# A change to a kernel

A Trainium2 kernel in raw Bass. Each change is traced through the code before it is run; then its result is given, and at the end why.

## The inputs

From the reference program:

~~~python
kernel_name = 'mk_sandwich_d1_jaxref_r4_ac2704'
_drawn_inputs = setup_inputs
def setup_inputs(seed: int=0):
    np.random.seed(seed)
    _w = jnp.asarray
    def _L0_attn_setup():
        import jax, jax.numpy as jnp
        import numpy as np
        DIM = 256
        HEADS = 16
        EPS = 1e-12
        key = jax.random.key(seed)
        ks = jax.random.split(key, 6)
        b, n, dim, h = (2, 512, DIM, HEADS)
        x = jax.random.normal(ks[0], (b, n, dim), dtype=jnp.float32)
        w_qkv = jax.random.normal(ks[1], (3 * dim, dim), dtype=jnp.float32) / np.sqrt(dim)
        w_out = jax.random.normal(ks[2], (dim, dim), dtype=jnp.float32) / np.sqrt(dim)
        b_out = jax.random.normal(ks[3], (dim,), dtype=jnp.float32) * 0.02
        norm_g = jnp.ones((1, h, 1, 1), dtype=jnp.float32)
        norm_b = jnp.zeros((1, h, 1, 1), dtype=jnp.float32)
        return {'x': x, 'w_qkv': w_qkv, 'w_out': w_out, 'b_out': b_out, 'norm_g': norm_g, 'norm_b': norm_b}
    _L0_attn_in = _L0_attn_setup()
    def _L0_ffn_setup():
        import jax, jax.numpy as jnp
        import numpy as np
        B, SEQ, DIM = (2, 1024, 256)
        E, S = (8, 128)
        HID = 4 * DIM
        SCALE = DIM ** 0.5
        def rmsnorm(x, gamma):
            n = jnp.linalg.norm(x, axis=-1, keepdims=True)
            return x / jnp.maximum(n, 1e-12) * SCALE * gamma
        key = jax.random.key(seed)
        ks = jax.random.split(key, 4)
        w_init = lambda k, shape: jax.random.normal(k, shape, dtype=jnp.float32) * 0.02
        return {'x': jax.random.normal(ks[0], (B, SEQ, DIM), dtype=jnp.float32), 'norm_gamma': jnp.ones((DIM,), jnp.float32), 'slot_norm_gamma': jnp.ones((DIM,), jnp.float32), 'slot_embeds': jax.random.normal(ks[1], (E, S, DIM), dtype=jnp.float32), 'w1': w_init(ks[2], (E, DIM, HID)), 'b1': jnp.zeros((E, HID), jnp.float32), 'w2': w_init(ks[3], (E, HID, DIM)), 'b2': jnp.zeros((E, DIM), jnp.float32)}
    _L0_ffn_in = _L0_ffn_setup()
    _d = {'L0_attn_x': _L0_attn_in['x'], 'L0_attn_w_qkv': _L0_attn_in['w_qkv'], 'L0_attn_w_out': _L0_attn_in['w_out'], 'L0_attn_b_out': _L0_attn_in['b_out'], 'L0_attn_norm_g': _L0_attn_in['norm_g'], 'L0_attn_norm_b': _L0_attn_in['norm_b'], 'L0_ffn_norm_gamma': _L0_ffn_in['norm_gamma'], 'L0_ffn_slot_norm_gamma': _L0_ffn_in['slot_norm_gamma'], 'L0_ffn_slot_embeds': _L0_ffn_in['slot_embeds'], 'L0_ffn_w1': _L0_ffn_in['w1'], 'L0_ffn_b1': _L0_ffn_in['b1'], 'L0_ffn_w2': _L0_ffn_in['w2'], 'L0_ffn_b2': _L0_ffn_in['b2']}
    _x0 = _d['L0_attn_x']
    _d['L0_attn_x'] = jax.random.normal(jax.random.fold_in(jax.random.key(seed), 1), (8, 512, 256), dtype=_x0.dtype)
    del _x0
    return _d
def setup_inputs(seed=0):
    import zlib
    import numpy as np
    out = dict(_drawn_inputs(seed))
    spreads = {'L0_attn_norm_g': (1.0, 0.2),
     'L0_attn_norm_b': (0.0, 0.1),
     'L0_ffn_norm_gamma': (1.0, 0.2),
     'L0_ffn_slot_norm_gamma': (1.0, 0.2),
     'L0_ffn_b1': (0.0, 0.1),
     'L0_ffn_b2': (0.0, 0.1)}
    factors = {'L0_attn_b_out': 4.533}
    for name, (base, spread) in spreads.items():
        noise = np.random.default_rng([zlib.crc32(name.encode()), seed]).standard_normal(out[name].shape)
        drawn = base * np.exp(spread * noise) if base else spread * noise
        out[name] = jnp.asarray(drawn.astype(out[name].dtype))
    for name, factor in factors.items():
        out[name] = (out[name] * factor).astype(out[name].dtype)
    return out
~~~

## The kernel

This version passes the check below. Parts that the changes do not touch are left out, as marked.

~~~python
from contextlib import ExitStack
import concourse.bass as bass
from concourse import mybir
from concourse.bass import ds
F32 = mybir.dt.float32
F32R = mybir.dt.float32r
ALU = mybir.AluOpType
ACT = mybir.ActivationFunctionType
AX = mybir.AxisListType
def attention_then_soft_moe(nc, x, wqkv_t, wout_t, bout, norm_g, norm_b, gamma, slot_gamma,
                            slots_in, w1, b1, w2, b2, identity, head_mask, head_pick, out):
    P = 128
    B, N, D = x.shape
    E, _, HID = w1.shape
    S = slots_in.shape[1]
    NT = N // P
    KD = D // P
    KH = HID // P
    HALVES = 2
    EH = E // HALVES
    BH = B // HALVES
    HALF = BH * S
    DZ = D + 2
    HPT = head_pick.shape[1]
# ... lines 25 to 28 left out
    GROUPS = KH // 2
# ... lines 30 to 42 left out
    with ExitStack() as ctx:
# ... lines 44 to 56 left out
        w2_mean = sb("w2_mean", [P, KH])
# ... lines 58 to 61 left out
        b1_sb = sb("b1_sb", [P, E * KH])
# ... lines 63 to 69 left out
        w2_raw = stage[:, KD * HID:].rearrange("p (k d) -> p k d", k=KH)
        both = ctx.enter_context(ExitStack())
# ... lines 72 to 84 left out
        with ExitStack() as scope:
            sb = sb_in(scope)
            at = 0
            def of_stage(*dims):
                nonlocal at
                size = dims[0] * dims[1]
                at += size
                return stage[:, at - size:at].rearrange("p (a b) -> p a b", a=dims[0])
# ... lines 93 to 147 left out
        with ExitStack() as scope:
# ... lines 149 to 152 left out
            w2_r = sb("w2_r", [P, 2, KH, D], F32R)
# ... lines 154 to 156 left out
            sl_sum = sb("sl_sum", [P, 4, HALF])
# ... lines 158 to 174 left out
        bank = [ctx.enter_context(nc.psum_tensor(f"bank{i}", [P, 512], F32)) for i in range(8)]
# ... lines 176 to 287 left out
        sl_split = sem("sl_split")
        h_in_psum = sem("h_in_psum")
        h_act = sem("h_act")
        h_hi = sem("h_hi")
        h_split = sem("h_split")
        eo_steps = sem("eo_steps")
        w1_summed = sem("w1_summed")
        sl_summed = sem("sl_summed")
# ... lines 296 to 306 left out
        w2_summed = sem("w2_summed")
        w2_centred = sem("w2_centred")
        b2_summed = sem("b2_summed")
        b2_centred = sem("b2_centred")
        mix_squared = sem("mix_squared")
        mix_rooted = sem("mix_rooted")
        mix_inverted = sem("mix_inverted")
        out_ready = sem("out_ready")
        end_mixed = sem("end_mixed")
        end_squared = sem("end_squared")
        end_rooted = sem("end_rooted")
        end_inverted = sem("end_inverted")
        end_ready = sem("end_ready")
        end_stored = sem("end_stored")
        N_CONSTS = 7
        N_BIAS = 2
        N_WARM = 11
        PAIRS = B // 2
        FIRST_SUM_AT, FIRST_MEAN_AT = (5, 6), 7
        FIRST_BIAS_AT = 8
        SECOND_SHIFT = [[], [0], [1, 2], [3], [4, 5], [6], [7], []]
        SECOND_EXP = [[], [0], [1], [2, 3], [4], [5], [6], [7]]
        BEGUN = 3
# ... lines 330 to 336 stand in the diff
            eng.wait_ge(snT_ready, KD * HALVES)
        def last_front_finished(eng):
            eng.wait_ge(heads_in_psum, B)
            eng.wait_ge(xn_split, B)
        def symmetric(b):
            return not isinstance(b, int) or b >= THIRD
        def sums_through(b, odd, it):
            if isinstance(b, int):
                return b + 1 if b < 2 else 2 + (b - 1) // 2
            return it + 3
        def is_batch(b, n):
            return isinstance(b, int) and b == n
        def xnT_bank(b, k):
            return bank[6 + k] if is_batch(b, 1) else bank[k]
        def heads_bank(b):
            return bank[4] if is_batch(b, 0) else bank[2]
        def neg_logits(b, m):
            return neg_lt0[:, m // 2, m % 2, :] if is_batch(b, 0) else neg_lt[:, m, :]
        def dispatch(b, m):
            return disp0[:, m % RING // 2, m % 2, :] if is_batch(b, 0) else disp[:, m % RING, :]
        def dispatch_cols(b, m):
            return [(neg_max0 if is_batch(b, 0) else neg_max)[:, m:m + 1],
                    (z_disp0 if is_batch(b, 0) else z_disp)[:, m:m + 1],
                    (rz_disp0 if is_batch(b, 0) else rz_disp)[:, m:m + 1]]
# ... lines 361 to 365 left out
        def experts_finished(eng):
            eng.wait_ge(eo_steps, E * HALVES * KH * BH)
            eng.wait_ge(eo_ready, E * HALVES * BH)
        def alone(eng):
            eng.nop(nofuse=True)
# ... lines 371 to 381 left out
        ALL_PRODUCTS = HALVES * KH + (E - 1) * GROUPS * PRODUCTS
        def products_through(e, g, n):
            return HALVES * KH + (e - 1) * (GROUPS * PRODUCTS) + g * PRODUCTS + n
        def tiles_through(e, g, i):
            return e * (HALVES * KH) + g * TILES + i
# ... lines 387 to 394 left out
        def right_through(e, n):
            return 2 + (e - 1) * 5 + n
# ... lines 397 to 400 left out
        def slots_raw(e, k, f):
            return slots_eo[:, ds(e * HALVES + f, 1), k * HALF:(k + 1) * HALF].rearrange("p a n -> p (a n)")
        def slot_source(e, n):
            return [None, None, sl_sum[:, 0], sl_sum[:, 3], sl_sum[:, 1], sl_sum[:, 2], slots_raw(e, 1, 1)][n]
        def w1_block(k, m, g):
            at = (m * GROUPS + g) * P
            return w1_raw[:, k, at:at + P]
# ... lines 408 to 411 left out
        def left_free(eng, e, g):
            if not is_batch(e, 1) or g:
                eng.wait_ge(h_in_psum, products_through(e, g - 1, 0))
        def right_free(eng, e, n):
            if is_batch(e, 1):
                eng.wait_ge(h_in_psum, KH if n < 2 else HALVES * KH)
            else:
                eng.wait_ge(h_in_psum, products_through(e - 1, GROUPS - 1, ORDER.index(n) + 1))
        def hidden_bank(e, i):
            if is_batch(e, 0):
# ... lines 422 to 425 left out
        def rest_of_eo(eng, b, u, h):
# ... lines 427 to 429 left out
            alone(eng)
# ... lines 431 to 437 left out
        def _(sp):
# ... lines 439 to 467 left out
            with sp.Fori(4, B) as b:
                sp.wait_ge(x_loaded, 16 * (b - 1))
                alone(sp)
# ... lines 471 to 485 left out
            def load_w2(e):
                sp.dma_start(w2_raw, w2_v[:, ds(e * KH, KH), :]).then_inc(w_loaded[1], 16)
# ... lines 488 to 549 left out
            for t in range(NT):
                sp.wait_ge(end_ready, t + 1)
                at = (B - 1) * NT + t
                sp.dma_start(out_v[:, at:at + 1, :], mix[:, 1, t:t + 1, :]).then_inc(end_stored, 16)
# ... lines 554 to 560 left out
        def _(pool):
# ... lines 562 to 573 left out
            def normalise_dispatch(b, m):
                pool.wait_ge(disp_inv, b * E + m + 1)
                alone(pool)
                nc.gpsimd.tensor_scalar(dispatch(b, m), dispatch(b, m), dispatch_cols(b, m)[2], 1.0,
                                        ALU.mult, ALU.mult).then_inc(disp_normed, 1)
            def rest_of_y(b, k):
                pool.wait_ge(y_hi, b * KD + k + 1)
                alone(pool)
                cols = slice(k * P, (k + 1) * P)
                nc.gpsimd.tensor_tensor(y_r[:, 1, :, cols], y_of(b)[:, :, cols], y_r[:, 0, :, cols].bitcast(F32),
                                        ALU.subtract).then_inc(y_split, 1)
            def centre_out_rows(j):
                pool.wait_ge(w2_summed, j + 1)
                nc.gpsimd.tensor_scalar(w2_raw[:, j, :], w2_raw[:, j, :], w2_mean[:, j:j + 1], None, ALU.subtract)\
                    .then_inc(w2_centred, 1)
            def weights_of(b, centre=False):
                for m in range(E):
                    if m in (4, 6):
                        rest_of_y(b, m // 2 - 2)
                    normalise_dispatch(b, m)
                    if centre and (b, m) in OUT_ROW_AT:
                        centre_out_rows(OUT_ROW_AT.index((b, m)))
            weights_of(0)
            with pool.Fori(1, B - 3) as b:
# ... lines 598 to 621 stand in the diff
                    pool.wait_ge(w_split[0], fills_through(e, g - 2, 2))
                s2, s3, s4 = [w1_sum[:, g % 2, n, :] for n in range(3)]
                at = (e - 1) * (4 * GROUPS) + 4 * g
                alone(pool)
                nc.gpsimd.tensor_tensor(s3, w1_block(0, 0, g), w1_block(0, 1, g), ALU.subtract).then_inc(w1_summed, 1)
                pool.wait_ge(w1_summed, at + 1)
                alone(pool)
                nc.gpsimd.tensor_tensor(w1_block(0, 1, g), w1_block(0, 1, g), w1_block(1, 1, g), ALU.add)\
                    .then_inc(w1_summed, 1)
                pool.wait_ge(w1_summed, at + 2)
                alone(pool)
                nc.gpsimd.tensor_tensor(s2, w1_block(0, 1, g), w1_block(0, 0, g), ALU.subtract).then_inc(w1_summed, 1)
                pool.wait_ge(w1_summed, at + 3)
                alone(pool)
                nc.gpsimd.tensor_tensor(s4, w1_block(1, 0, g), s2, ALU.subtract).then_inc(w1_summed, 1)
# ... lines 637 to 649 stand in the diff
                expert(e)
            expert(E - 1, last=True)
        @block.tensor
        def _(pe):
            def transpose_xn(b, first, odd=False, it=0):
                if first:
                    half_of_xn(0)
                pe.wait_ge(xn_ready, b + 1)
                if not first and not is_batch(b, 1):
                    pe.wait_ge(qT_ready, b * KD)
                    if not odd:
                        pe.wait_ge(vb_kept, sums_through(b - 1, True, it))
                for k in range(KD):
                    for t in range(NT // 2 if first or is_batch(b, 1) else 0, NT):
                        last = pe.transpose(xnT_bank(b, k)[:, t * P:(t + 1) * P], xn[:, t, k * P:(k + 1) * P], ident[:])
                    last.then_inc(xnT_in_psum, 1)
            def half_of_xn(b):
                pe.wait_ge(half_normed, b + 1)
                for k in range(KD):
                    for t in range(NT // 2):
                        pe.transpose(xnT_bank(b, k)[:, t * P:(t + 1) * P], xn[:, t, k * P:(k + 1) * P], ident[:])
            def gram_of_x(b, first):
                if first:
                    pe.wait_ge(half_split, 1)
                else:
                    pe.wait_ge(xn_split, b + 1)
                    if is_batch(b, 1):
# ... lines 677 to 699 left out
            def gram_times_k(b):
                pe.wait_ge(gram_split, b + 1)
                pe.wait_ge(wqkv_split, 2)
                if not is_batch(b, 0):
# ... lines 704 to 720 left out
            def value_sums(b):
                pair = slice(b, b + 1) if is_batch(b, 0) or is_batch(b, 1) else slice(0, 2)
# ... lines 723 to 729 left out
            def queries(b):
                pe.wait_ge(xnT_split, b + 1)
                pe.wait_ge(wqkv_split, 1)
                if is_batch(b, 1):
# ... lines 734 to 748 left out
            def outputs(b, first):
# ... lines 750 to 753 left out
                for t in range(NT):
                    for h in range(KD):
                        at = (t % 2) * D + h * P
                        last = pe.matmul(bank[6 + t // 2][:, at:at + P], qT[:, h, t * P:(t + 1) * P],
                                         heads[:, h, 1, :], start=True, stop=True)
                last.then_inc(o_in_psum, 1)
            def norms(b):
                pe.wait_ge(qGq_ready, b + 1)
                for t in range(NT):
                    for h in range(KD):
                        at = (t * KD + h) * HPT
                        last = pe.matmul(bank[3][:, at:at + HPT], qGq[:, h, t * P:(t + 1) * P], head_sel[:],
# ... lines 766 to 791 left out
            def attention(b, odd, it=0, back=True, first_back=False, second_back=False, before_y=False):
                if is_batch(b, 0) or is_batch(b, 1):
# ... lines 794 to 893 left out
            def leftover(b, m, first=False, last=False):
                at = 1 if first else 0
                if m == at:
# ... lines 897 to 902 left out
                if m == at:
# ... lines 904 to 953 left out
            def hidden(i):
                f, j = divmod(i, KH)
# ... lines 956 to 959 left out
                if j == 0:
                    pe.wait_ge(sl_split, f + 1)
                if i >= AHEAD:
                    pe.wait_ge(h_act, i - RING + (i > 2 * RING))
# ... lines 964 to 973 left out
                                         start=(first and n == 0 and c % 2 == 0), stop=(last and n == 2),
                                         skip_group_check=True)
                    done.then_inc(eo_steps, 1)
            def first_out(i):
                f, j = divmod(i, KH)
                pe.wait_ge(h_split, i + 1)
                if i == 0:
                    pe.wait_ge(w_split[1], 2)
                    pe.wait_ge(slots_ready, B * HALVES * KD)
                    pe.wait_ge(comb_shifted, B * E)
                out_rows(f, i % RING, j, j == 0, j == KH - 1)
            for i in range(HALVES * KH):
                if i % KH != 3:
                    hidden(i)
                if i % KH == 2 and i != 2:
                    hidden(i + 1)
                if i == 3:
                    hidden(i)
                for n in FIRST_OUTS.get(i, [i - 2]):
                    first_out(n)
            def product(e, g, n):
                if n in (0, 2):
                    pe.wait_ge(w_split[0], fills_through(e, g, 1 + n // 2))
                if g == 0:
                    pe.wait_ge(sl_split, right_through(e, 1 if is_batch(e, 1) and n == 0 else [2, 2, 3, 2, 4, 4, 5][n]))
                if n == 3 and is_batch(e, 1) and g == 0:
                    pe.wait_ge(h_act, HALVES * KH - 1)
                elif n == 3:
                    pe.wait_ge(tile_added, added_through(e, g, 0))
                elif n in (1, 2, 4, 5):
                    pe.wait_ge(part_kept, parts_through(e, g, {1: 1, 2: 1, 4: 2, 5: 3}[n]))
                elif n == 6:
                    pe.wait_ge(tile_added, added_through(e, g, 1))
                x = chain_bank(g)
                target = [x, bank[3], x, bank[1], x, x, bank[1]][n]
                for s, (a, c) in enumerate(PASSES):
                    done = pe.matmul(target[:, :], w1_op[:, g % 2, a, LEFT_AT[n], :], slot_operand(n)[:, c, :],
                                     start=(n in (0, 3) and s == 0), stop=(s == 2), skip_group_check=True)
                done.then_inc(h_in_psum, 1)
            def expert_out(e, g, a):
                pe.wait_ge(h_split, tiles_through(e, g, OUT_NEEDS[a]))
                if a == 0:
                    pe.wait_ge(w_split[1], w2_through(e, g + 1))
                if g == 0 and a % 2 == 0:
                    pe.wait_ge(eo_ready, e * HALVES * BH - (BH if a == 0 else 0))
                j = g + GROUPS if a in (1, 2) else g
                out_rows(a // 2, a, j, g == 0 and a % 2 == 0, g == GROUPS - 1 and a % 2 == 1)
            def expert_group(e, g, before):
                product(e, g, 0)
                product(e, g, 3)
                before(0)
                product(e, g, 1)
                product(e, g, 2)
                before(1)
                product(e, g, 4)
                before(2)
                product(e, g, 5)
                product(e, g, 6)
                before(3)
# ... lines 1033 to 1044 stand in the diff
                    expert_group(e, 0, lambda a: expert_out(e - 1, GROUPS - 1, a))
                for g in range(1, GROUPS):
                    expert_group(e, g, lambda a: expert_out(e, g - 1, a))
            expert(1, first=True)
            with pe.Fori(2, E) as e:
                expert(e)
            for a in range(TILES):
                expert_out(E - 1, GROUPS - 1, a)
            def combine(b, u, last=False):
                if not (isinstance(b, int) and b < 2):
                    pe.wait_ge(out_ready, b - 1)
                tail = 2 if last else 0
                order = [(m, t) for m in range(E - tail) for t in range(NT)]
                order += [(m, t) for t in range(NT) for m in range(E - tail, E)]
                for m, t in order:
                    if t == 0 and m % EH == 0:
                        pe.wait_ge(eor_split[m // EH], b + 1)
                    if t == 0:
                        pe.wait_ge(comb_split, b * E + m + 1)
                    for n, (i, j) in enumerate(PASSES):
                        done = pe.matmul(bank[4 * u + t][:, 0:DZ], comb_r[:, m % RING, i, t * P:(t + 1) * P],
                                         eo_r[u][:, j, m, :], start=(m == 0 and n == 0),
                                         stop=(m == E - 1 and n == 2))
# ... lines 1068 to 1071 left out
            pe.wait_ge(h_act, E * HALVES * KH)
# ... lines 1073 to 1083 left out
        def _(sc):
# ... lines 1085 to 1106 left out
            def round_first():
                half = NT // 2
                sc.wait_ge(half_normed, 1)
                act_fn(xn_r[:, 0, 0:half], xn[:, 0:half], ACT.Copy).then_inc(half_hi, 1)
                sc.wait_ge(xn_ready, 1)
                act_fn(xn_r[:, 0, half:NT], xn[:, half:NT], ACT.Copy).then_inc(xn_hi, 1)
# ... lines 1113 to 1128 left out
            def round_xnT(b, odd, it=0):
                if not is_batch(b, 0):
# ... lines 1131 to 1166 left out
            def round_oT(b, first, odd, it=0):
# ... lines 1168 to 1170 left out
                for h in range(KD):
                    sc.wait_ge(oT_in_psum, b * KD + h + 1)
                    alone(sc)
# ... lines 1174 to 1190 left out
            def square_x2(b, begin, end):
                for t in range(begin, end):
# ... lines 1193 to 1198 left out
                    alone(sc)
                    at = b * NT + t
                    act_fn(squares[:], proj[:, t, :], ACT.Square, scale=-1.0,
                           bias=mv_x[:, ds(at, 1), 0:1].rearrange("p a c -> p (a c)"),
                           accum_out=x2_sq[:, ds(at, 1)]).then_inc(x2_squared, 1)
# ... lines 1204 to 1212 left out
            def attention(b, odd, it=0, front=True, following=True, back=True, end=True, first_back=False,
# ... lines 1214 to 1216 left out
                if is_batch(b, 0) or is_batch(b, 1):
# ... lines 1218 to 1260 left out
                if before_y:
                    round_yT(0, first=True, at=0)
# ... lines 1263 to 1265 left out
            def round_yT(b, first=False, at=6):
                for k in range(KD):
# ... lines 1268 to 1270 left out
                    act_fn(yT_r[:, 0, k, :], bank[at + k][:, :], ACT.Copy).then_inc(yT_hi, 1)
# ... lines 1272 to 1280 left out
            round_first()
# ... lines 1282 to 1319 left out
            def keep_slots(b, h, k):
                sc.wait_ge(slots_in_psum, (b * HALVES + h) * KD + k + 1)
                alone(sc)
                dst = slots_eo[:, h * EH * HALVES:(h + 1) * EH * HALVES, :].rearrange("p (e f) n -> p e (f n)", f=HALVES)
                at = b * S + b // BH * (KD * HALF - BH * S) + k * HALF
                act_fn(dst[:, :, ds(at, S)], bank[4 + k][:, :].rearrange("p (e s) -> p e s", e=EH), ACT.Copy,
# ... lines 1326 to 1356 left out
            def weights_of(b, second=False, last=False):
                for m in range(E):
                    if is_batch(b, 2) and m % 2:
                        square_proj(B - 1, begin=m // 2, end=m // 2 + 1)
                    if is_batch(b, 4) and m < NT:
                        square_x2(B - 1, m, m + 1)
                    if is_batch(b, b) and (b, m) in OUT_ROW_AT:
# ... lines 1364 to 1373 left out
                    if is_batch(b, 3) and m == 0:
                        root_proj(B - 1)
                    if is_batch(b, 5) and m == 0:
# ... lines 1377 to 1387 left out
            def round_weights(n, c):
                sc.wait_ge(w_loaded[n], 16)
                if n == 1:
                    sc.wait_ge(w2_centred, KH + c - 1)
# ... lines 1392 to 1394 left out
            sc.wait_ge(y_split, B * KD)
            round_dispatch(B - 1, E - 2, False)
            keep_slots(B - 1, 0, 0)
            round_dispatch(B - 1, E - 1, False)
            round_weights(0, 0)
            round_weights(0, 1)
            exp_combine(B - 1, 0)
            keep_slots(B - 1, 0, 1)
            exp_combine(B - 1, 1)
            exp_combine(B - 1, 2)
            sc.wait_ge(slots_in_psum, (B - 1) * HALVES * KD + KD)
            round_weights(1, 0)
            exp_combine(B - 1, 3)
            round_weights(1, 1)
            keep_slots(B - 1, 1, 0)
            for m in range(4, E):
                exp_combine(B - 1, m)
            def activate(i):
                sc.wait_ge(h_in_psum, i + 1)
                if i == 0:
                    sc.wait_ge(bias_loaded, 16 * N_BIAS)
                if i >= 2:
# ... lines 1417 to 1422 stand in the diff
                act_fn(act_r[:, i % RING, 0, :], act[:, i % 2, :], ACT.Copy).then_inc(h_hi, 1)
            def keep_part(e, g, i):
                sc.wait_ge(h_in_psum, products_through(e, g, [1, 4, 5][i]))
                if i == 1:
                    sc.wait_ge(h_split, tiles_through(e, g, -1))
                to = [bank[3][:, :], kept_tile(g, 3), act[:, 2, :]][i]
                act_fn(to, chain_bank(g)[:, :], ACT.Copy).then_inc(part_kept, 1)
            def gelu(e, g, i):
                tile = TILE_OF[i]
                source = [bank[3][:, :], act[:, 2, :], chain_bank(g)[:, :], kept_tile(g, 3)][i]
                if i in (0, 2):
                    sc.wait_ge(h_in_psum, products_through(e, g, 3 if i == 0 else 6))
                    sc.wait_ge(h_split, tiles_through(e, g, 0 if i else -1 if is_batch(e, 1) and g == 0 else -3))
                else:
                    sc.wait_ge(tile_added, added_through(e, g, 1 + i // 2))
                j = g + GROUPS if i in (1, 2) else g
                alone(sc)
                act_fn(kept_tile(g, tile), source, ACT.Gelu, bias=b1_sb[:, ds(e * KH + j, 1)]).then_inc(h_act, 1)
            def round_tile(e, g, i):
                tile = TILE_OF[i]
                sc.wait_ge(h_act, tiles_through(e, g, i + 1))
                sc.wait_ge(eo_steps, (tiles_through(e, g, tile + 1) - TILES) * BH)
                act_fn(act_r[:, tile, 0, :], kept_tile(g, tile), ACT.Copy).then_inc(h_hi, 1)
            def round_w1(e, g, step):
                left_free(sc, e, g)
                sc.wait_ge(w1_summed, (e - 1) * (4 * GROUPS) + 4 * g + 2 + 2 * step)
                if step == 0:
                    act_fn(w1_op[:, g % 2, 0, 0:4, :], w1_direct(g), ACT.Copy).then_inc(w_hi[0], 1)
                else:
                    act_fn(w1_op[:, g % 2, 0, 4:7, :], w1_sum[:, g % 2], ACT.Copy).then_inc(w_hi[0], 1)
            def round_w2(e, p):
                sc.wait_ge(w2_summed, 3 * e + KH)
                if p == 0:
                    sc.wait_ge(eo_steps, 56 if is_batch(e, 1) else (e - 1) * HALVES * KH * BH + 32)
                elif p == 1:
                    sc.wait_ge(eo_steps, e * HALVES * KH * BH)
# ... lines 1459 to 1461 left out
            def cast_pair(e, pair):
                right_free(sc, e, 1 if pair == 0 else 5)
                if pair:
                    sc.wait_ge(sl_summed, 4 * (e - 1) + 4)
                alone(sc)
                if pair == 0:
                    act_fn(sl_low[:, 0:2, 0], slots_eo[:, ds(e * HALVES, 1), :]
                           .rearrange("p a (k n) -> p (a k) n", k=KD), ACT.Copy).then_inc(sl_hi, 1)
                else:
                    act_fn(sl_high[:, 0:2, 0], sl_sum[:, 1:3], ACT.Copy).then_inc(sl_hi, 1)
            def cast_slots(e, n):
                right_free(sc, e, n)
                sc.wait_ge(sl_summed, 4 * (e - 1) + 4)
                act_fn(slot_operand(n)[:, 0], slot_source(e, n), ACT.Copy).then_inc(sl_hi, 1)
            def round_combine(b, u, m, first=False):
                if m == 0:
                    sc.wait_ge(comb_loaded[u], 16 * (b // 2 + 1))
                if m >= RING or not first:
                    sc.wait_ge(comb_used, b * E + m - RING + 1)
                act_fn(comb_r[:, m % RING, 0, :], comb_in[u][:, m, :], ACT.Copy).then_inc(comb_hi, 1)
            def round_eo(b, u, h):
                if not (isinstance(b, int) and b < 2):
                    sc.wait_ge(comb_used, (b - 1) * E)
# ... lines 1485 to 1492 stand in the diff
                    weights_finished(sc)
                    round_w1(1, 0, 0)
                    round_w1(1, 0, 1)
# ... lines 1496 to 1506 stand in the diff
                elif not first:
                    gelu(e - 1, GROUPS - 1, 3)
                    round_tile(e - 1, GROUPS - 1, 3)
                if 0 < g < GROUPS - 1:
                    round_w1(e, g + 1, 0)
                    round_w1(e, g + 1, 1)
                elif g and not last:
                    cast_slots(e + 1, 3)
                    cast_pair(e + 1, 0)
                keep_part(e, g, 1)
# ... lines 1517 to 1523 stand in the diff
                    round_w2(e, g)
                elif g == GROUPS - 1 and not last:
                    round_w1(e + 1, 0, 0)
                    round_w1(e + 1, 0, 1)
                gelu(e, g, 1)
                round_tile(e, g, 1)
                if g == 1:
                    round_w2(e, 2)
                gelu(e, g, 2)
                round_tile(e, g, 2)
                if g == 1:
                    round_w2(e, 3)
                if g == GROUPS - 1 and not last:
                    cast_slots(e + 1, 2)
            for g in range(GROUPS):
                expert_group(1, g, first=(g == 0))
            with sc.Fori(2, E - 1) as e:
                for g in range(GROUPS):
                    expert_group(e, g)
            for g in range(GROUPS):
                expert_group(E - 1, g, last=True)
            gelu(E - 1, GROUPS - 1, 3)
# ... lines 1546 to 1597 left out
        def _(dve):
# ... lines 1599 to 1671 left out
            def stats_of_x(b):
# ... lines 1673 to 1677 left out
                alone(dve)
# ... lines 1679 to 1733 left out
            def keep_sums(b, it=0):
                pair = slice(b, b + 1) if is_batch(b, 0) or is_batch(b, 1) else slice(0, 2)
# ... lines 1736 to 1764 left out
            def rest_of_oT(b, odd):
                for h in range(KD):
                    dve.wait_ge(oT_hi, b * KD + h + 1)
                    alone(dve)
# ... lines 1769 to 1785 left out
            def add_proj(b, begin=0, end=NT):
                if begin == 0:
# ... lines 1788 to 1790 left out
                    alone(dve)
# ... lines 1792 to 1799 left out
            def attention(b, odd, it=0, front=True, following=True, back=True, end=True, first_back=False,
# ... lines 1801 to 1803 left out
                if is_batch(b, 0) or is_batch(b, 1):
# ... lines 1805 to 1849 left out
                if before_y:
                    for k in range(KD):
                        rest_of_yT(0, k, at=0)
# ... lines 1853 to 1869 left out
            def make_y(b, free=True):
# ... lines 1871 to 1874 left out
                for t in range(NT):
                    at = b * NT + t
                    last = v.tensor_scalar(y_of(b)[:, t, :], x2[:, t, :], mv_x[:, ds(at, 1), 0:1].rearrange(
                        "p a c -> p (a c)"), sc_y[:, ds(at, 1)], ALU.subtract, ALU.mult)
                last.then_inc(y_ready, 1)
            def rest_of_yT(b, k, at=6):
                dve.wait_ge(yT_hi, b * KD + k + 1)
                v.tensor_tensor(yT_r[:, 1, k, :], bank[at + k][:, :], yT_r[:, 0, k, :].bitcast(F32),
# ... lines 1883 to 1981 left out
            def weights_of(b, second=False, last=False):
# ... lines 1983 to 1987 left out
                for m in range(E):
# ... lines 1989 to 2004 left out
                    if is_batch(b, 3) and m % 2:
                        add_proj(B - 1, m // 2, m // 2 + 1)
                    if is_batch(b, 5) and m == 4:
# ... lines 2008 to 2030 left out
                v.tensor_copy(sl_r[f][:, 0], slots_of(0, f)).then_inc(sl_hi, 1)
            def rest_of_slots(f):
                dve.wait_ge(sl_hi, f + 1)
                v.tensor_tensor(sl_r[f][:, 1], slots_of(0, f), sl_r[f][:, 0].bitcast(F32), ALU.subtract)\
                    .then_inc(sl_split, 1)
            def slots_of(e, f):
                return slots_eo[:, ds(e * HALVES + f, 1), :].rearrange("p a (k n) -> p (a k) n", k=KD)
            def rest_of_pair(e, pair):
                dve.wait_ge(sl_hi, 2 + 4 * (e - 1) + (4 if pair else 1 if is_batch(e, 1) else 2))
                alone(dve)
                hi, lo = [(sl[:, 0:2, 0], sl[:, 0:2, 1]) for sl in (sl_low, sl_high)][pair]
                v.tensor_tensor(lo, sl_sum[:, 1:3] if pair else slots_of(e, 0), hi.bitcast(F32), ALU.subtract)\
                    .then_inc(sl_split, 1)
            def rest_of_operand(e, n):
                dve.wait_ge(sl_hi, 2 + 4 * (e - 1) + (3 if n == 2 else 2 if is_batch(e, 1) else 1))
                alone(dve)
                v.tensor_tensor(slot_operand(n)[:, 1], slot_source(e, n), slot_operand(n)[:, 0].bitcast(F32),
                                ALU.subtract).then_inc(sl_split, 1)
            def split_last_operand(e):
                right_free(dve, e, 6)
                alone(dve)
                v.tensor_copy(slot_operand(6)[:, 0], slots_raw(e, 1, 1)).then_inc(sl_cast, 1)
                dve.wait_ge(sl_cast, e)
# ... lines 2054 to 2059 stand in the diff
                v.tensor_tensor(w1_op[:, g % 2, 1, cols, :], w1_sum[:, g % 2] if step else w1_direct(g),
                                w1_op[:, g % 2, 0, cols, :].bitcast(F32), ALU.subtract).then_inc(w_split[0], 1)
            def rest_of_w2(e, p):
                dve.wait_ge(w_hi[1], w2_through(e, p + 1))
                for j in (p, p + GROUPS):
                    last = v.scalar_tensor_tensor(out=w2_r[:, 1, j, :], in0=w2_raw[:, j, :],
                                                  scalar=w2_mean[:, j:j + 1], in1=w2_r[:, 0, j, :].bitcast(F32),
                                                  op0=ALU.add, op1=ALU.subtract)
                last.then_inc(w_split[1], 1)
            invert_sum(B - 1, E - 1)
            dve.wait_ge(slots_ready, BH * HALVES * KD)
            round_slots(0)
            shift_of_tokens(B - 1, False)
            rest_of_dispatch(B - 1, E - 2)
            rest_of_dispatch(B - 1, E - 1)
            shift_combine(B - 1, 0)
            shift_combine(B - 1, 1)
            rest_of_slots(0)
            shift_combine(B - 1, 2)
            rest_of_weights(0, 0)
            shift_combine(B - 1, 3)
            rest_of_weights(0, 1)
# ... lines 2082 to 2100 left out
            def keep_eo(e, f):
                dve.wait_ge(b2_centred, 2)
                if is_batch(e, 0):
                    dve.wait_ge(eo_steps, (f + 1) * KH * BH)
                else:
                    dve.wait_ge(eo_steps, (e + 1) * (HALVES * KH * BH) - (0 if f else 2 * BH))
                for c in range(BH // 2):
                    alone(dve)
# ... lines 2109 to 2120 left out
            def sum_rows(e, c):
                dve.wait_ge(w_loaded[1], 16 * (e + 1))
                cols = slice(c * KH // 2, (c + 1) * KH // 2)
                v.tensor_reduce(w2_mean[:, cols], w2_raw[:, cols, :], AX.X, ALU.add).then_inc(w2_summed, 1)
            def mean_of_rows(e):
                dve.wait_ge(w2_summed, 3 * e + KH - 1)
                v.tensor_scalar(w2_mean[:], w2_mean[:], -1.0 / D, None, ALU.mult).then_inc(w2_summed, 1)
            def centre_bias(c, step):
                es = slice(c * EH, (c + 1) * EH)
                if step == 0:
# ... lines 2131 to 2135 left out
                                    ALU.subtract).then_inc(b2_centred, 1)
            for i in range(HALVES * KH):
                if i == KH + 1:
                    keep_eo(0, 0)
                rest_of_first_act(i)
                if i == BEGUN:
                    dve.wait_ge(slots_ready, (B - 1) * HALVES * KD + KD)
                    round_slots(1)
                    rest_of_slots(1)
                for c in range(2):
                    if i == FIRST_SUM_AT[c]:
                        sum_rows(1, c)
                        centre_bias(c, 0)
                    if i == FIRST_BIAS_AT:
                        centre_bias(c, 1)
                if i == FIRST_MEAN_AT:
                    mean_of_rows(1)
                    dve.wait_ge(b2_summed, 2)
                    v.tensor_scalar(b2_mean[:], b2_mean[:], 1.0 / D, None, ALU.mult).then_inc(b2_summed, 1)
                if i == KH + 2:
                    weights_finished(dve)
                    rest_of_w1(1, 0, 0)
# ... lines 2158 to 2164 stand in the diff
                    rest_of_tile(e, g - 1, 2)
                elif not first:
                    rest_of_tile(e - 1, GROUPS - 1, 2)
                if g == 0:
                    rest_of_pair(e, 1)
                if g == 1:
                    keep_eo(e - 1, 1)
                elif g == GROUPS - 1 and not last:
                    sum_rows(e + 1, 1)
                    mean_of_rows(e + 1)
                if g:
                    rest_of_tile(e, g - 1, 3)
                elif not first:
# ... lines 2178 to 2196 stand in the diff
                    rest_of_w1(e + 1, 0, 0)
                add_tile(e, g, 1)
                if g == 0:
                    rest_of_w2(e, 0)
                rest_of_tile(e, g, 1)
                if g == 1:
                    rest_of_w2(e, 2)
                    rest_of_w2(e, 3)
                elif g == 2 and not last:
                    sum_rows(e + 1, 0)
                elif g == GROUPS - 1 and not last:
                    rest_of_w1(e + 1, 0, 1)
                    rest_of_operand(e + 1, 2)
            for g in range(GROUPS):
                expert_group(1, g, first=(g == 0))
            with dve.Fori(2, E - 1) as e:
                for g in range(GROUPS):
                    expert_group(e, g)
            for g in range(GROUPS):
                expert_group(E - 1, g, last=True)
            rest_of_tile(E - 1, GROUPS - 1, 2)
            rest_of_tile(E - 1, GROUPS - 1, 3)
# ... lines 2219 to 2229 left out
            def mix_with_x2(b, u):
# ... lines 2231 to 2236 left out
                alone(dve)
# ... lines 2238 to 2304 left out
~~~

## The check

Each version is built for the chip and then run in the instruction-level simulator with its race detector on. The run must end, and the outputs must be finite and agree with the reference within bounds. A version can fail by a data race, a semaphore race, a deadlock, NaN or inf, wrong values, a read of memory that it has not written, or a refusal by the build. The simulator fills memory that was never written with NaN and refuses most reads of bytes that still belong to an earlier tile.

## Change 1, to the kernel above

~~~diff
--- before.py
+++ after.py
@@ -330,7 +330,7 @@
         BEGUN_COMBINE = 4
         THIRD = 3
         AHEAD = 5
-        FIRST_OUTS = {0: [], 1: [], 2: [], 3: [], 4: [0], 5: [1], 6: [2, 3], 7: [4, 5]}
+        FIRST_OUTS = {0: [], 1: [], 2: [], 3: [], 4: [0], 5: [1], 6: [2, 3], 7: [4, 5], 14: [], 15: []}
         OUT_ROW_AT = [(B - 3, 3), (B - 3, 5), (B - 2, 1), (B - 2, 3), (B - 2, 5), (B - 1, 1), (B - 1, 3), (B - 1, 5)]
         def attention_finished(eng):
             eng.wait_ge(proj_ready, B)
@@ -598,24 +598,17 @@
                 weights_of(b)
             for b in range(B - 3, B):
                 weights_of(b, centre=True)
-            def combine_slots(e):
-                if not is_batch(e, 1):
-                    pool.wait_ge(sl_split, right_through(e - 1, 5))
+            def combine_first_slots():
                 t1, t2, t3, t4 = sl_sum[:, 3], sl_sum[:, 0], sl_sum[:, 1], sl_sum[:, 2]
-                at = 4 * (e - 1)
-                alone(pool)
-                nc.gpsimd.tensor_tensor(t3, slots_raw(e, 1, 1), slots_raw(e, 0, 1), ALU.subtract)\
+                nc.gpsimd.tensor_tensor(t3, slots_raw(1, 1, 1), slots_raw(1, 0, 1), ALU.subtract)\
                     .then_inc(sl_summed, 1)
-                pool.wait_ge(sl_summed, at + 1)
-                alone(pool)
-                nc.gpsimd.tensor_tensor(t1, slots_raw(e, 0, 1), slots_raw(e, 0, 0), ALU.subtract)\
+                pool.wait_ge(sl_summed, 1)
+                nc.gpsimd.tensor_tensor(t1, slots_raw(1, 0, 1), slots_raw(1, 0, 0), ALU.subtract)\
                     .then_inc(sl_summed, 1)
-                pool.wait_ge(sl_summed, at + 2)
-                alone(pool)
-                nc.gpsimd.tensor_tensor(t2, slots_raw(e, 1, 1), t1, ALU.subtract).then_inc(sl_summed, 1)
-                pool.wait_ge(sl_summed, at + 3)
-                alone(pool)
-                nc.gpsimd.tensor_tensor(t4, slots_raw(e, 1, 0), t2, ALU.subtract).then_inc(sl_summed, 1)
+                pool.wait_ge(sl_summed, 2)
+                nc.gpsimd.tensor_tensor(t2, slots_raw(1, 1, 1), t1, ALU.subtract).then_inc(sl_summed, 1)
+                pool.wait_ge(sl_summed, 3)
+                nc.gpsimd.tensor_tensor(t4, slots_raw(1, 1, 0), t2, ALU.subtract).then_inc(sl_summed, 1)
             def combine_w1(e, g):
                 pool.wait_ge(w_loaded[0], 16 * (e + 1))
                 if not is_batch(e, 1) or g >= 2:
@@ -637,13 +630,11 @@
             def expert(e, last=False):
                 combine_w1(e, 1)
                 combine_w1(e, 2)
-                if not last:
-                    combine_slots(e + 1)
                 combine_w1(e, 3)
                 if not last:
                     combine_w1(e + 1, 0)
             weights_finished(pool)
-            combine_slots(1)
+            combine_first_slots()
             combine_w1(1, 0)
             expert(1)
             with pool.Fori(2, E - 1) as e:
@@ -1033,12 +1024,14 @@
             def expert(e, first=False):
                 if first:
                     product(e, 0, 0)
-                    first_out(HALVES * KH - 2)
+                    first_out(HALVES * KH - 4)
                     product(e, 0, 3)
+                    first_out(HALVES * KH - 3)
                     product(e, 0, 1)
                     product(e, 0, 2)
+                    first_out(HALVES * KH - 2)
+                    product(e, 0, 4)
                     first_out(HALVES * KH - 1)
-                    product(e, 0, 4)
                     product(e, 0, 5)
                     product(e, 0, 6)
                 else:
@@ -1417,6 +1410,7 @@
                     sc.wait_ge(h_split, i - 1)
                 act_fn(act[:, i % 2, :], hidden_bank(0, i)[:, :], ACT.Gelu, bias=b1_sb[:, i % KH:i % KH + 1])\
                     .then_inc(h_act, 1)
+            def round_first(i):
                 sc.wait_ge(h_act, i + 1)
                 if i >= RING:
                     sc.wait_ge(eo_steps, (i - RING + 1) * BH)
@@ -1485,8 +1479,9 @@
                 alone(sc)
                 es = slice(h * EH, (h + 1) * EH)
                 act_fn(eo_r[u][:, 0, es, 0:D], eo_rows(b)[:, es], ACT.Copy).then_inc(eor_hi, 1)
-            for i in range(HALVES * KH):
+            for i in range(HALVES * KH - 1):
                 activate(i)
+                round_first(i)
                 if i == 0:
                     keep_slots(B - 1, 1, 1)
                 if i == KH:
@@ -1496,11 +1491,17 @@
                 if i == KH + 3:
                     cast_pair(1, 0)
             cast_slots(1, 3)
-            cast_slots(1, 2)
+            activate(HALVES * KH - 1)
             def expert_group(e, g, first=False, last=False):
                 keep_part(e, g, 0)
+                if first:
+                    round_first(HALVES * KH - 1)
+                    cast_slots(e, 2)
                 if g == 0:
                     cast_pair(e, 1)
+                if first:
+                    round_w1(e, 1, 0)
+                    round_w1(e, 1, 1)
                 if g:
                     gelu(e, g - 1, 3)
                     round_tile(e, g - 1, 3)
@@ -1517,7 +1518,7 @@
                 gelu(e, g, 0)
                 round_tile(e, g, 0)
                 keep_part(e, g, 2)
-                if g == 0:
+                if g == 0 and not first:
                     round_w1(e, 1, 0)
                     round_w1(e, 1, 1)
                 if g < 2:
@@ -2054,6 +2055,20 @@
                 alone(dve)
                 v.tensor_tensor(slot_operand(6)[:, 1], slots_raw(e, 1, 1), slot_operand(6)[:, 0].bitcast(F32),
                                 ALU.subtract).then_inc(sl_split, 1)
+            def combine_slots(e, step):
+                t1, t2, t3, t4 = sl_sum[:, 3], sl_sum[:, 0], sl_sum[:, 1], sl_sum[:, 2]
+                at = 4 * (e - 1)
+                if step:
+                    dve.wait_ge(sl_summed, at + 2)
+                    alone(dve)
+                    v.tensor_tensor(t2, slots_raw(e, 1, 1), t1, ALU.subtract).then_inc(sl_summed, 1)
+                    dve.wait_ge(sl_summed, at + 3)
+                    alone(dve)
+                    v.tensor_tensor(t4, slots_raw(e, 1, 0), t2, ALU.subtract).then_inc(sl_summed, 1)
+                else:
+                    alone(dve)
+                    v.tensor_tensor(t3, slots_raw(e, 1, 1), slots_raw(e, 0, 1), ALU.subtract).then_inc(sl_summed, 1)
+                    v.tensor_tensor(t1, slots_raw(e, 0, 1), slots_raw(e, 0, 0), ALU.subtract).then_inc(sl_summed, 1)
             def rest_of_w1(e, g, step):
                 dve.wait_ge(w_hi[0], fills_through(e, g, step + 1))
                 cols = slice(4 * step, 4 + 3 * step)
@@ -2158,7 +2173,8 @@
                     rest_of_w1(1, 0, 1)
                 if i == KH + 4:
                     rest_of_pair(1, 0)
-            rest_of_operand(1, 3)
+                if i == HALVES * KH - 2:
+                    rest_of_operand(1, 3)
             rest_of_operand(1, 2)
             def expert_group(e, g, first=False, last=False):
                 if g:
@@ -2178,19 +2194,26 @@
                     rest_of_tile(e - 1, GROUPS - 1, 3)
                 if g == 0:
                     split_last_operand(e)
+                    if first:
+                        rest_of_w1(e, 1, 0)
+                        rest_of_w1(e, 1, 1)
                 elif g < GROUPS - 1:
                     rest_of_w1(e, g + 1, 0)
                     rest_of_w1(e, g + 1, 1)
+                    if g == 2 and not last:
+                        combine_slots(e + 1, 0)
                 elif not last:
                     rest_of_operand(e + 1, 3)
                     rest_of_pair(e + 1, 0)
                 rest_of_tile(e, g, 0)
                 add_tile(e, g, 0)
+                if g == 2 and not last:
+                    combine_slots(e + 1, 1)
                 if g == 0:
                     if not first:
                         keep_eo(e - 1, 0)
-                    rest_of_w1(e, 1, 0)
-                    rest_of_w1(e, 1, 1)
+                        rest_of_w1(e, 1, 0)
+                        rest_of_w1(e, 1, 1)
                 elif g == 1:
                     rest_of_w2(e, 1)
                 elif g == GROUPS - 1 and not last:
~~~

### Trace

1. The diff, hunk by hunk.
   - `FIRST_OUTS` gains 14 and 15, both empty.
   - Pool: `combine_slots(e)` becomes `combine_first_slots()` for expert 1 only. The later calls go, with their wait on `sl_split`.
   - PE: `expert(1, first=True)` now holds `first_out` 12, 13, 14 and 15 between products.
   - ACT: `activate` is split into `activate` and `round_first(i)`. Tile 15 is rounded after `keep_part(1, 0, 0)`, `cast_slots(1, 2)` moves there, and `round_w1(1, 1, *)` comes earlier.
   - DVE: new `combine_slots(e, step)` on `sl_sum` and `sl_summed`. `rest_of_operand(1, 3)` moves to i = 14, and `rest_of_w1(1, 1, *)` comes earlier.

2. Numbers: D = 256, HID = 1024, KH = 8, GROUPS = 4, E = B = 8, BH = 4. Expert 0 has 16 hidden tiles. RING is not printed, but `act_r[:, i % RING]` and the four tiles per group fit 4.

3. Name check: does the second `round_first(i)` break the earlier `round_first()`? The earlier call is executed before the second `def` rebinds the name, so it takes the old body. Closed.

4. `sl_summed` now has two incrementing engines. Pool brings it to 4 with waits at 1, 2 and 3. DVE first increments it in `expert_group(1, 2)`. By then `rest_of_pair(1, 1)` has waited `sl_hi >= 6`, and the ACT casts behind that count waited `sl_summed >= 4`. Increments 5 to 8 are therefore ordered after the waits for 4. For a middle trip, e = 4 makes expert 5 with at = 16: waits at 18 and 19, end at 20, and the ACT cast waits 4*4+4 = 20. The last call makes expert 7, because `last` skips it.

5. Overwriting `sl_sum`: ACT reads all four blocks for expert e before `sl_hi` reaches 2+4(e-1)+4, which `rest_of_pair(e, 1)` waits for in group 0. The new writes come in group 2 on DVE, after DVE's own reads, and `split_last_operand(e)` in group 0 has waited on `sl_cast` behind those reads. t2 reads t1 behind `sl_summed >= at + 2`, and t4 reads t2 behind `at + 3`, which the Trainium skill's VectorE page asks of a same-engine read-after-write. t3 and t1 touch different blocks. `slots_raw(e + 1)` is another expert's region than `keep_eo(e - 1)` writes. Closed.

6. Pool loses its `sl_split` wait. The remaining `combine_w1` calls wait on `w_loaded[0]` and on `w_split[0]` for group g-2, so running ahead is bounded.

7. Deadlock around tile 15? DVE at i = 14 waits `sl_hi >= 4`, which is `cast_slots(1, 3)`, which waits `h_in_psum >= 16`. PE issues `hidden(15)` behind `h_act >= 12` only. `keep_part(1, 0, 0)` needs product 0, whose operands are ready at DVE i = 10 and 12. `round_first(15)` then needs `eo_steps >= 12*4 = 48`, and outputs 0 to 11 were issued by i = 13. `h_hi` = 16 lets DVE finish tile 15, and `cast_slots(1, 2)` gives `sl_hi` = 5 and `sl_split` = 5 for product 2. Product 4 needs the second kept part, which needs product 2. No cycle appears.

8. `round_w1(1, 1, *)` needs `h_in_psum >= 16` and Pool sums 6 and 8. DVE's matching `rest_of_w1` calls come after `split_last_operand(1)`. ACT reaches those rounds without waiting for that DVE work, so this closes as well.

9. Now the PE's first product. Old order at i = 15: `hidden(15)`, then `first_out(13)` with `pe.wait_ge(h_split, 14)`, then `product(1, 0, 0)`. That wait carried the fact that tile 13 had been activated, rounded and subtracted. In the new order `first_out(12)` and `first_out(13)` both follow product 0. What still precedes it?
   - `hidden(15)`: `h_act >= 15 - 4 + 1 = 12`, so tiles 0 to 11 are read.
   - `product`, n = 0: `w_split[0]` for the first fill, made by DVE at i = 10.
   - `sl_split >= right_through(1, 1) = 3`, made by `rest_of_pair(1, 0)` at i = 12, after `rest_of_first_act(12)`. Tile 12 is read.
   - No `h_act` wait exists for n = 0; the one for 15 belongs to n = 3.
   Tile 13 is not covered.

10. Does tile 13 live in `chain_bank(0)`? Both bank helpers are left out, so this is inferred from the waits. Tiles 0 to 4 have no `h_act` wait. Tiles 5 to 8 wait `h_act >= i - 4`, so tile i may take the bank of tile i-5. Tiles 9 and up wait `h_act >= i - 3`, so tile i may take the bank of tile i-4. With banks in natural order, tiles 5, 6, 7, 8 take banks 0, 1, 2, 3, and tiles 13, 14, 15 take banks 0, 1, 2, with tile 12 in bank 3. Product 3 writes `bank[1]` behind `h_act >= 15`, exactly tile 14's activation. This matches the inferred map. `chain_bank` must avoid banks 1 and 3, leaving 0 and 2; bank 2 would hold tile 15, which even the old waits did not cover. So `chain_bank(0)` is most likely bank 0, holding tile 13.

11. The consequence: product 0 writes bank 0 with `start` set and covers all 512 columns, while ACT's `activate(13)` reads that bank. ACT reaches it after activating and rounding tile 12. PE may go on once `h_act` is 12 and `sl_split` is 3, and neither orders that read. The PSUM page of the Trainium skill says a TensorE write and a ScalarE read in one bank and quadrant must be kept apart by a semaphore. In-order PE issue adds nothing, since no earlier PE instruction waits for tile 13.

12. Product 3 keeps `h_act >= 15`. `keep_part(1, 0, 0)` writes bank 3 on ACT behind that engine's own `h_act` waits in `round_first`, which cover `activate(12)`'s read of it. `first_out(14)` and `first_out(15)` carry their own `h_split` waits. These places hold.

13. Weighing: the slot sums moved to DVE are ordered, and the semaphore counts agree. The fault met first is the lost `h_split >= 14` before `product(1, 0, 0)`, leaving bank 0 open between ACT's read of tile 13 and the PE write. It rests on an inferred bank map that the printed waits support. The forecast is a data race on a PSUM bank.

Verdict before the run: it fails with a data race (chance of passing: 30 in 100).

### Result

The version failed with a data race.

~~~text
PsumBankConflict: PSUM bank conflict (core 0): PE WRITE(bank0) and the earlier Activation READ(bank0) both use PSUM bank 0, partitions 0-31, and nothing orders them: the earlier instruction is Activation instruction #497 and engine PE is only synchronized with Activation instructions through #496.
Prior Instruction I-6239 : ACT Activation wait:S[h_split]>=12 out=[dt.float32@act_set+512:[[2560, 128], [1, 512]]] in=[dt.float32@bank0_set:[[512, 128], [1, 512]], dt.float32@b1_sb_set+5:[[64, 128], [1, 1]], 1, 0] func=ActivationFunctionType.Gelu  update:S[h_act]++1
Current Instruction I-3360 :  PE Matmult wait:S[sl_split]>=3 out=[dt.float32@bank0_set:[[512, 128], [1, 512]]] in=[dt.float32r@snT_set:[[4096, 128], [1, 512]], dt.float32r@w1_op_set:[[3584, 128], [1, 128]]] start_tensor_calc=True stop_tensor_calc=False tile_size=(128, 128) tile_position=(0, 0) 
~~~

## Trying a fix

Steps 9 to 11 found this. `h_split>=12` and bias column 5 identify `activate(13)`, reading `bank0`; the PE write carrying `sl_split>=3` is `product(1, 0, 0)`. A repair must count that read: `h_act >= 14` does so and leaves both later outputs where the change put them.

~~~diff
--- before.py
+++ after.py
@@ -988,5 +988,7 @@
                 if g == 0:
                     pe.wait_ge(sl_split, right_through(e, 1 if is_batch(e, 1) and n == 0 else [2, 2, 3, 2, 4, 4, 5][n]))
-                if n == 3 and is_batch(e, 1) and g == 0:
+                if n == 0 and is_batch(e, 1) and g == 0:
+                    pe.wait_ge(h_act, HALVES * KH - 2)
+                elif n == 3 and is_batch(e, 1) and g == 0:
                     pe.wait_ge(h_act, HALVES * KH - 1)
                 elif n == 3:
~~~

The fourteenth `h_act` increment belongs to `activate(13)`, so the write to bank 0 follows its read. That activation needs `h_split >= 12`; tile 12's rounding before it needs `eo_steps >= 36`. Outputs 0 to 11 are issued before product 0, so no cycle appears. Product 3 still waits for 15. The remaining risk is a fault in the moved slot sums or early rounds that the bank conflict hid, since some helpers are left out. Chance of passing: 85 in 100.

The patched version passed the check.

The run confirms that the wait for 14 closes the bank 0 conflict and that no other fault shows in the simulator; the patched version was not run on a chip. The patch cures the fault: it orders product 0's write after that read. The run tested no hunk alone, and that the remaining waits form no cycle rested partly on left-out helpers.

## Why change 1 failed

The PSUM page of the Trainium skill decides: accesses by two engines to one bank and quadrant need a semaphore between them. Before the change, `first_out(13)` ran ahead of product 0 and its `pe.wait_ge(h_split, i + 1)` supplied that order. On a chip an overlap could give wrong results: that page reports `PSUM_COLLISION` and wrong read data, and an earlier PE write would replace tile 13's sums.

The trace in hindsight. The forecast was right. Step 9 decided it: it listed waits left before product 0 and found tile 13 uncovered. It left out `h_split >= 12` from `first_out(11)`, which covers only tiles 0 to 11. Step 11 named the same pair as the message. Recounted and holding: `h_act` 15 - 4 + 1 = 12, `sl_split` 3, `eo_steps` 12 * 4 = 48, `w1_summed` 6 and 8, `sl_summed` 18, 19 and 20 for expert 5.

Step 10 rested on left-out lines, since `hidden_bank` and `chain_bank` are not printed. It inferred the map from the waits, and the message confirms bank 0 for both tile 13 and the first product. The patched version keeps the moved slot sums, the split `round_first` and the new PE order, so its pass supports steps 4 to 8 in the simulator.

To carry over. When work that carries a wait is moved behind its engine's first access to a reused PSUM bank, check whether that wait (here `h_split` at 14) was the only thing that ordered another engine's earlier accesses to that bank, and recount what the remaining waits cover.
